# Transformer layer: softmax attention, linear attention and gated experts in sequence

A Trainium2 kernel in raw Bass, and a series of changes to it. Each change is traced through the code, then its result is given.

`build` runs three functions in turn, `softmax_attention`, `linear_attention` and `experts`, which pass `y2_d`, `z_d` and `r1_d` to one another through DRAM. Each function gives every engine its own program over 8 batches and overlaps neighbouring batches; the first function keeps three batches in flight as front, exponent and tail. Float32 operands are split into a high and a low float32r part, and `mm3` sums three matmuls of those parts in PSUM. In `softmax_attention`, GpSimd forms the two parts of the rotated queries and keys in `qk`, and SP copies them by DMA into the stacked buffers `qs` and `kp`, which alternate by batch. Within a function, order between engines and DMAs comes from counted semaphores: a wait in the batch programs names the total that must have been reached by that batch.

## The inputs

The reference program's inputs, by name, type and shape:

~~~text
L0_attn_x: float32 [8, 512, 256]
L0_attn_Wq: float32 [256, 1024]
L0_attn_Wk: float32 [256, 1024]
L0_attn_Wv: float32 [256, 1024]
L0_attn_proj: float32 [64, 64]
L0_attn_Wo: float32 [1024, 256]
L0_attn_bo: float32 [256]
L0_ffn_g1: float32 [256]
L0_ffn_g2: float32 [256]
L0_ffn_wq: float32 [256, 256]
L0_ffn_wk: float32 [256, 64]
L0_ffn_wv: float32 [256, 64]
L0_ffn_wo: float32 [256, 256]
L0_ffn_gate: float32 [256, 4]
L0_ffn_w1: float32 [4, 256, 768]
L0_ffn_w2: float32 [4, 768, 256]
L0_ffn_w3: float32 [4, 256, 768]
~~~

## The kernel

This version passes the check below. Parts that the changes do not touch are left out, as marked.

~~~python
from contextlib import ExitStack
import concourse.bass as bass
from concourse import mybir
F32 = mybir.dt.float32
F32R = mybir.dt.float32r
BF16 = mybir.dt.bfloat16
ALU = mybir.AluOpType
ACT = mybir.ActivationFunctionType
AX = mybir.AxisListType.X
P = 128
B, S, D = 8, 512, 256
NJ = S // P
KT = D // P
LN_EPS = 1e-5
RMS_EPS = 1.1920928955078125e-07
LIN_EPS = 1e-6
NH, NKV, HD = 16, 4, 16
NU = NH // 2
NQ = NH // 4
PARTS_Q = ((0, 0), (16, 1), (48, 0))
PARTS_K = ((0, 0), (16, 0), (48, 1))
SHIFT_ROW = 32
P_OFF = (0, 512, 1024, 896)
LH, LD = 16, 64
INNER = LH * LD
NP_ = LH // 2
PW = 2 * LD + 2
NE, HID = 4, 768
NM = HID // P
class Steps:
    def __init__(self, sem, per):
        self.sem, self.per, self.b, self.k = sem, per, 0, 0
    def start(self, b):
        self.b, self.k = b, 0
    def link(self, eng, ins):
        self.k += 1
        assert self.k <= self.per, "more steps than counted"
        ins.then_inc(self.sem, 1)
        eng.wait_ge(self.sem, self.b * self.per + self.k)
    def end(self):
        assert self.k == self.per, (self.k, self.per)
def first(b):
    return isinstance(b, int) and b == 0
def mm3(nc, out, lh, ll, rh, rl, start, stop):
    nc.tensor.matmul(out, lh, rh, start=start, stop=False)
    nc.tensor.matmul(out, lh, rl, start=False, stop=False)
    return nc.tensor.matmul(out, ll, rh, start=False, stop=stop)
def softmax_attention(nc, x, g1, wq, wk, wv, wo, ident_d, mask_d, cos_d, sin_d, y2_d):
    x_v = x.rearrange("b (j p) d -> b p j d", p=P)
    y2_v = y2_d.rearrange("b (j p) d -> b p j d", p=P)
    with ExitStack() as ctx:
        def sb(name, shape, dt=F32):
            return ctx.enter_context(nc.sbuf_tensor(name, shape, dt))
        def sem(name):
            return ctx.enter_context(nc.semaphore(name))
        ident = sb("ident", [P, P])
        identb = sb("identb", [P, P], BF16)
        maskM = sb("maskM", [P, P], BF16)
        maskE = sb("maskE", [P, P], BF16)
        cos = sb("cos", [P, S])
        sin = sb("sin", [P, S])
        g1c = sb("g1c", [P, KT])
        WQ, WK, WV = 2 * D, 4 * 64, NKV * HD
        wA = [sb(f"wA{i}", [P, KT, WQ + WK + WV], F32R) for i in range(2)]
        wO = [sb(f"wO{i}", [P, KT, D], F32R) for i in range(2)]
        zrow = sb("zrow", [2, 1, S])
        x_sb = sb("x_sb", [P, NJ, D])
        st = sb("st", [P, NJ, 6])
        mv = sb("mv", [P, NJ, 2])
        vin = sb("vin", [P, 2, NJ])
        inv = sb("inv", [P, 2, NJ])
        vt = sb("vt", [P, NJ])
        sc = sb("sc", [P, NJ])
        mhalf = sb("mhalf", [P, 2 * NJ])
        xr = sb("xr", [P, NJ, D])
        xrT = [sb(f"xrT{i}", [P, KT, S], F32R) for i in range(2)]
        rc = sb("rc", [P, 3, S])
        rs = sb("rs", [P, 3, S])
        raw = rc[:, 0:KT, :]
        mask = rs[:, 0, 0:P]
        qk = [sb(f"qk{i}", [P, 3, S], F32R) for i in range(2)]
        qs = [sb(f"qs{i}", [P, NU, S], F32R) for i in range(2)]
        kp = [sb(f"kp{i}", [P, 2, NKV, S], F32R) for i in range(2)]
        v32 = [sb(f"v32{i}", [P, NJ, NKV, 32]) for i in range(2)]
        negm = sb("negm", [P, NJ, P])
        negT = sb("negT", [NH, S], F32R)
        prob = sb("prob", [P, 2, 4, 1280])
        oT = sb("oT", [P, 2, S])
        rsum = sb("rsum", [P, NJ, 4])
        on2 = sb("on2", [P, NJ, D])
        o2T = [sb(f"o2T{i}", [P, KT, S], F32R) for i in range(2)]
        y2 = sb("y2", [P, NJ, D])
        ps = ctx.enter_context(nc.psum_tensor("ps", [P, 8, 512], F32))
        FRONT, MAXB, EXPB, PVB, TAILB = 0, 2, 4, 6, 7
        consts_loaded = sem("consts_loaded")
        weights_loaded = sem("weights_loaded")
        pool_prep = Steps(sem("pool_prep_step"), 1)
        dve_prep = Steps(sem("dve_prep_step"), 3)
        weights_ready = sem("weights_ready")
        zeros_ready = sem("zeros_ready")
        mask_turned = sem("mask_turned")
        x_loaded = sem("x_loaded")
        stats_ready = sem("stats_ready")
        roots_ready = sem("roots_ready")
        xr_ready = sem("xr_ready")
        ln_steps = Steps(sem("ln_step"), 6)
        front_psum = sem("front_psum")
        front_evac = sem("front_evac")
        front_hi = sem("front_hi")
        parts_ready = sem("parts_ready")
        parts_steps = Steps(sem("parts_step"), 6)
        stacked = sem("stacked")
        max_psum = sem("max_psum")
        max_evac = sem("max_evac")
        shift_loaded = sem("shift_loaded")
        exp_psum = sem("exp_psum")
        exp_done = sem("exp_done")
        pv_done = sem("pv_done")
        pv_evac = sem("pv_evac")
        ot_psum = sem("ot_psum")
        ot_recip = sem("ot_recip")
        ot_evac = sem("ot_evac")
        tail_psum = sem("tail_psum")
        tail_hi = sem("tail_hi")
        tail_evac = sem("tail_evac")
        y2_stored = sem("y2_stored")
        NF, NM_, NX, NT = 10, 6 * NU, 5 * NU, 4
        STACKS = NH * 3 + 2 + 2 * NKV * 3
        MUNITS = [(3, (0,)), (3, (1,)), (2, (0,)), (2, (1,)), (1, (0, 1)), (0, (0, 1))]
        XUNITS = [[(0, 0)], [(0, 1), (0, 3)], [(1, 0)], [(1, 1), (1, 3)], [(0, 2), (1, 2)]]
        def order(f, e, t):
            E = [("exp", u, k) for u in range(NU) for k in range(5)] if e is not None else []
            T = [("tail", k, 0) for k in range(NT)] if t is not None else []
            F = [("front", k, 0) for k in range(NF - 1)] if f is not None else []
            M = [("max", u, k) for u in range(NU) for k in range(6)] if f is not None else []
            out = []
            def exps(n):
                for _ in range(min(n, len(E))):
                    out.append(E.pop(0))
                    _, u, k = out[-1]
                    if k == 2 and u and u % 2 == 0:
                        out.append(("pv", u // 2 - 1, 0))
                    if k == 1 and u % 2 == 1 and u > 1:
                        out.append(("ot", u // 2 - 1, 0))
            while T:
                exps(3)
                out.append(T.pop(0))
            while F:
                exps(1)
                out.append(F.pop(0))
            while M:
                left = len(M)
                exps(1 if len(E) * 2 >= left or left % 2 else 0)
                out.append(M.pop(0))
            exps(len(E))
            if f is not None:
                out.append(("shift", 0, 0))
            if e is not None:
                out += [("pv", NQ - 1, 0), ("ot", NQ - 1, 0)]
            return out
        def sync_part(sp, f, e, t, par):
            if f is not None:
                if not first(f):
                    sp.wait_ge(xr_ready, NJ * f)
                sp.dma_start(x_sb[:], x_v[f]).then_inc(x_loaded, 16)
            if f is not None:
                q, k = qs[par][:].bitcast(F32), kp[par][:].bitcast(F32)
                if not (isinstance(f, int) and f < 2):
                    sp.wait_ge(exp_psum, NX * (f - 1))
                if first(f):
                    sp.wait_ge(zeros_ready, 1)
                for a in range(2):
                    r = 64 * a + SHIFT_ROW
                    sp.dma_start(q[r:r + 1, :, :], zrow[a:a + 1, :, :].broadcast_to([1, NU, S])).then_inc(stacked, 16)
                for T in range(2):
                    sp.wait_ge(parts_ready, 3 * f + 1 + T)
                    for v in range(8):
                        u, a = 4 * T + v // 2, v % 2
                        for r, h in PARTS_Q:
                            sp.dma_start(q[64 * a + r:64 * a + r + HD, u, :],
                                         qk[h][HD * v:HD * v + HD, T, :].bitcast(F32)).then_inc(stacked, 16)
                sp.wait_ge(parts_ready, 3 * f + 3)
                for a in range(2):
                    for g in range(NKV):
                        for r, h in PARTS_K:
                            at = 64 * a + HD * g
                            sp.dma_start(k[64 * a + r:64 * a + r + HD, a, g, :],
                                         qk[h][at:at + HD, 2, :].bitcast(F32)).then_inc(stacked, 16)
            if t is not None:
                sp.wait_ge(tail_evac, NT * t + NT)
                sp.dma_start(y2_v[t], y2[:]).then_inc(y2_stored, 16)
            if f is not None:
                sp.wait_ge(front_evac, NF * (f + 1))
                for a in range(2):
                    r = 64 * a + SHIFT_ROW
                    sp.dma_start(qs[par][r:r + 1, :, :].bitcast(F32), negT[NU * a:NU * a + NU, :].bitcast(F32)).then_inc(shift_loaded, 16)
        def pe_part(pe, f, e, t, par):
            for what, n, k in order(f, e, t):
                if what == "front":
                    bank = ps[:, FRONT + n % 2, :]
                    if not (first(f) and n < 2):
                        pe.wait_ge(front_evac, NF * f + n - 1)
                    if n < KT:
                        pe.wait_ge(xr_ready, NJ * f + NJ)
                        for j in range(NJ):
                            last = nc.tensor.transpose(bank[:, j * P:(j + 1) * P], xr[:, j, n * P:(n + 1) * P], ident[:])
                    elif n < 8:
                        if n == KT:
# ... lines 209 to 222 left out
                elif what == "max":
                    j, heads = MUNITS[k]
                    m = 6 * n + k
                    if m == 0:
                        pe.wait_ge(stacked, 16 * STACKS * (f + 1))
                    if not (first(f) and m < 2):
                        pe.wait_ge(max_evac, NM_ * f + m - 1)
# ... lines 230 to 294 left out
        def act_part(act, f, e, t, par):
            for what, n, k in order(f, e, t):
# ... lines 297 to 301 left out
                elif what == "exp":
# ... lines 303 to 311 left out
                    else:
                        o = prob[:, q % 2, s:s + 2, P_OFF[2]:P_OFF[2] + 256]
                        w = ps[:, EXPB + m % 2, :].rearrange("p (a q) -> p a q", a=2)
                    nc.scalar.activation(o, w, ACT.Exp, scale=HD ** -0.5).then_inc(exp_done, 1)
                elif what == "pv":
                    act.wait_ge(pv_done, NQ * e + n + 1)
# ... lines 318 to 325 left out
        def dve_part(dve, f, e, t, par):
            if f is not None:
                ln_steps.start(f)
                dve.wait_ge(x_loaded, 16 * (f + 1))
                for j in range(NJ - 1):
                    nc.vector.bn_stats(st[:, j, :], x_sb[:, j, :])
# ... lines 332 to 339 left out
                ln_steps.link(dve, nc.vector.tensor_tensor(vt[:], vt[:], var, ALU.mult))
                nc.vector.tensor_scalar(vin[:, 1, :], vt[:], RMS_EPS, None, ALU.add).then_inc(stats_ready, 1)
                dve.wait_ge(roots_ready, f + 1)
                ln_steps.link(dve, nc.vector.tensor_tensor(sc[:], inv[:, 0, :], inv[:, 1, :], ALU.mult))
# ... lines 344 to 346 left out
                for j in range(NJ):
                    nc.vector.tensor_scalar(xr[:, j, :], x_sb[:, j, :], mv[:, j, 0:1], sc[:, j:j + 1],
                                            ALU.subtract, ALU.mult).then_inc(xr_ready, 1)
            for what, n, k in order(f, e, t):
                bank = ps[:, FRONT + n % 2, :]
                if what == "front":
# ... lines 353 to 356 left out
                    elif n < 8:
                        T, rot = (n - 2) // 2, n % 2
                        dve.wait_ge(front_psum, NF * f + n + 1)
                        if rot == 0 and T == 0 and not first(f):
                            dve.wait_ge(parts_ready, 3 * f)
                        nc.vector.tensor_tensor((rs if rot else rc)[:, T, :], bank, (sin if rot else cos)[:],
                                                ALU.mult).then_inc(front_evac, 1)
# ... lines 364 to 370 left out
                elif what == "max":
# ... lines 372 to 380 left out
                    else:
                        dst = negm[:, j, heads[0] * NU + n:heads[0] * NU + n + 1]
                    nc.vector.tensor_reduce(dst, src, AX, ALU.max, negate=True).then_inc(max_evac, 1)
                elif what == "shift":
                    dve.wait_ge(front_psum, NF * (f + 1))
                    if not first(f):
                        dve.wait_ge(shift_loaded, 32 * f)
                    nc.vector.tensor_copy(negT[:], ps[0:NH, FRONT + 1, :]).then_inc(front_evac, 1)
                elif what == "ot":
                    dve.wait_ge(ot_psum, NQ * e + n + 1)
                    if n == 0 and t is not None:
                        dve.wait_ge(tail_psum, NT * t + KT)
                    o = ps[:, TAILB, :].rearrange("p (j s c) -> p j s c", j=NJ, s=4)
                    nc.vector.reciprocal(rsum[:], o[:, :, :, HD]).then_inc(ot_recip, 1)
                    dve.wait_ge(ot_recip, NQ * e + n + 1)
                    nc.vector.tensor_tensor(on2[:, :, n * 64:(n + 1) * 64].rearrange("p j (s c) -> p j s c", s=4),
                                            o[:, :, :, 0:HD], rsum[:].unsqueeze(3).broadcast_to([P, NJ, 4, HD]),
                                            ALU.mult).then_inc(ot_evac, 1)
                elif what == "tail":
                    if n < KT:
                        dve.wait_ge(tail_hi, KT * t + n + 1)
                        nc.vector.tensor_tensor(o2T[1][:, n, :], ps[:, TAILB, :], o2T[0][:, n, :].bitcast(F32),
                                                ALU.subtract).then_inc(tail_evac, 1)
                    else:
                        dve.wait_ge(tail_psum, NT * t + n + 1)
                        if n == KT and not first(t):
                            dve.wait_ge(y2_stored, 16 * t)
                        j = 2 * (n - KT)
                        nc.vector.tensor_copy(y2[:, j:j + 2, :],
                                              ps[:, TAILB, :].rearrange("p (j d) -> p j d", j=2)).then_inc(tail_evac, 1)
        def pool_part(pool, f, e, t, par):
            if f is None:
                return
            pool.wait_ge(stats_ready, f + 1)
            nc.gpsimd.tensor_tensor(inv[:].rearrange("p a j -> p (a j)"), vin[:].rearrange("p a j -> p (a j)"),
                                    mhalf[:], ALU.pow).then_inc(roots_ready, 1)
            parts_steps.start(f)
            for T in range(3):
                pool.wait_ge(front_evac, NF * f + 2 * T + 4)
                if T == 0 and not first(f):
                    pool.wait_ge(stacked, 16 * STACKS * f)
                parts_steps.link(pool, nc.gpsimd.tensor_tensor(qk[0][:, T, :], rc[:, T, :], rs[:, T, :], ALU.add))
                parts_steps.link(pool, nc.gpsimd.tensor_tensor(rc[:, T, :], rc[:, T, :], rs[:, T, :], ALU.add))
                nc.gpsimd.tensor_tensor(qk[1][:, T, :], rc[:, T, :], qk[0][:, T, :].bitcast(F32),
                                        ALU.subtract).then_inc(parts_ready, 1)
            parts_steps.end()
        def program(eng, part):
            part(eng, 0, None, None, 0)
            part(eng, 1, 0, None, 1)
            with eng.Fori(1, B // 2) as i:
                part(eng, 2 * i, 2 * i - 1, 2 * i - 2, 0)
                part(eng, 2 * i + 1, 2 * i, 2 * i - 1, 1)
            part(eng, None, B - 1, B - 2, 0)
            part(eng, None, None, B - 1, 1)
        block = ctx.enter_context(nc.Block())
        @block.sync
        def _(sp):
            sp.dma_start(ident[:], ident_d).then_inc(consts_loaded, 16)
            sp.dma_start(mask, mask_d).then_inc(consts_loaded, 16)
            sp.dma_start(cos[:], cos_d).then_inc(consts_loaded, 16)
            sp.dma_start(sin[:], sin_d).then_inc(consts_loaded, 16)
            sp.dma_start(g1c[:], g1.rearrange("(k p) -> p k", p=P), allow_slow_non_contiguous=True).then_inc(consts_loaded, 16)
            sp.dma_start(raw[:, :, 0:D], wq.rearrange("(k p) n -> p k n", p=P)).then_inc(weights_loaded, 16)
            sp.dma_start(raw[:, :, D:D + WV], wk.rearrange("(k p) n -> p k n", p=P)).then_inc(weights_loaded, 16)
            sp.dma_start(raw[:, :, D + WV:D + 2 * WV], wv.rearrange("(k p) n -> p k n", p=P)).then_inc(weights_loaded, 16)
            sp.dma_start(on2[:, 0:KT, :], wo.rearrange("(k p) n -> p k n", p=P)).then_inc(weights_loaded, 16)
            program(sp, sync_part)
            sp.wait_ge(y2_stored, 16 * B)
        @block.tensor
        def _(pe):
            pe.wait_ge(consts_loaded, 16 * 5)
            nc.tensor.transpose(ps[:, TAILB, 0:P], mask, ident[:]).then_inc(mask_turned, 1)
            pe.wait_ge(weights_ready, 2)
            pe.wait_ge(zeros_ready, 1)
            program(pe, pe_part)
        @block.scalar
        def _(act):
            program(act, act_part)
# ... lines 459 to 472 left out
        def _(dve):
# ... lines 474 to 484 left out
            q = raw[:, :, 0:D]
            def halves(ap):
                return ap.rearrange("p k (h c) -> p k h c", c=HD)
            for kt in range(KT):
# ... lines 489 to 520 left out
def linear_attention(nc, x, wq, wk, wv, proj, wo, bo, ident_d, y2_d, z_d, r1_d):
    def tiles(ap):
        return ap.rearrange("b (j p) d -> b p j d", p=P)
    x_v, y2_v, z_v, r1_v = map(tiles, (x, y2_d, z_d, r1_d))
    with ExitStack() as ctx:
        def sb(name, shape, dt=F32):
            return ctx.enter_context(nc.sbuf_tensor(name, shape, dt))
        def sem(name):
            return ctx.enter_context(nc.semaphore(name))
# ... lines 530 to 533 left out
        WQ, WK, WV = ([sb(f"{n}{i}", [P, KT, INNER], F32R) for i in range(2)] for n in ("WQ", "WK", "WV"))
        WO = [sb(f"WO{i}", [P, NP_, D], F32R) for i in range(2)]
# ... lines 536 to 553 left out
        ps = ctx.enter_context(nc.psum_tensor("ps2", [P, 8, 512], F32))
        RING, OTB, KVB, YB = 0, 2, 4, 7
# ... lines 556 to 589 left out
        NR = 16 + NP_ + KT
        NRD, NRA = 8 + NP_ + KT, 8
        NUM = [(KVB + i // 3, (i % 3) * PW) for i in range(NP_)]
# ... lines 593 to 602 left out
        def pe_turn(pe, n):
            for kt in range(KT):
                if not first(n):
                    ring_free(pe, n - 1, NR - KT + kt)
                if kt == 0:
                    pe.wait_ge(xn_ready, NJ * n + NJ)
                for j in range(NJ):
                    last = nc.tensor.transpose(ps[:, RING + kt, j * P:(j + 1) * P], xn[:, j, kt * P:(kt + 1) * P], ident[:])
                last.then_inc(ring_psum, 1)
# ... lines 612 to 640 left out
            def num(j):
                if j:
                    pe.wait_ge(num_evac, NJ * b + j)
                for p in range(NP_):
                    bank, at = NUM[p]
                    last = nc.tensor.matmul(ps[:, bank, at:at + PW], qf[:, p, j * P:(j + 1) * P], kvb[:, p, :],
                                            start=True, stop=True)
                last.then_inc(num_psum, 1)
            def turn(j):
                pe.wait_ge(num_evac, NJ * b + j + 1)
                for h in range(2):
                    if not (first(b) and j == 0):
                        pe.wait_ge(ot_evac, 2 * NJ * b + 2 * j + h - 1)
                    for p in range(4):
                        pp = 4 * h + p
                        last = nc.tensor.transpose(ps[:, OTB + h, p * P:(p + 1) * P], on[:, j % 2, pp * P:(pp + 1) * P], ident[:])
                    last.then_inc(ot_psum, 1)
            def out(j):
                pe.wait_ge(ot_evac, 2 * NJ * b + 2 * j + 2)
                if j % 2 == 0 and not (first(b) and j == 0):
                    pe.wait_ge(y_evac, 2 * b + j // 2)
                for p in range(NP_):
                    l = [oT[i][:, j % 2, p, :] for i in range(2)]
                    last = mm3(nc, ps[:, YB, (j % 2) * D:(j % 2 + 1) * D], *l, WO[0][:, p, :], WO[1][:, p, :],
                               p == 0, p == NP_ - 1)
                last.then_inc(y_psum, 1)
# ... lines 667 to 680 left out
        def act_turn(act, n):
            for kt in range(KT):
                act.wait_ge(ring_psum, NR * n + kt + 1)
                nc.scalar.copy(xnT[0][:, kt, :], ps[:, RING + kt, :]).then_inc(t_hi, 1)
# ... lines 685 to 716 left out
        def dve_norm(dve, n):
            ln_steps.start(n)
            dve.wait_ge(x_loaded, 16 * (n + 1))
            for j in range(NJ):
                last = nc.vector.bn_stats(st[:, j, :], x_sb[:, j, :])
            ln_steps.link(dve, last)
            nc.vector.memset(pad[:], 0.0)
            for j in range(NJ):
                last = nc.vector.bn_aggr(mv[:, j, :], st[:, j, :])
            ln_steps.link(dve, last)
            nc.vector.tensor_scalar(vin[:], mv[:, :, 1:2].rearrange("p j o -> p (j o)"), LN_EPS, None,
                                    ALU.add).then_inc(stats_ready, 1)
            ln_steps.end()
            dve.wait_ge(roots_ready, n + 1)
            if not first(n):
                dve.wait_ge(ring_psum, NR * (n - 1) + KT)
            for j in range(NJ):
                nc.vector.tensor_scalar(xn[:, j, :], x_sb[:, j, :], mv[:, j, 0:1], inv[:, j:j + 1],
                                        ALU.subtract, ALU.mult).then_inc(xn_ready, 1)
            dve.wait_ge(xn_ready, NJ * (n + 1))
            dve.wait_ge(y2_loaded, 16 * (n + 1))
            nc.vector.tensor_tensor(r1[:], r1[:], xn[:], ALU.add).then_inc(r1_ready, 1)
        def dve_turn(dve, n):
            for kt in range(KT):
                dve.wait_ge(t_hi, KT * n + kt + 1)
                nc.vector.tensor_tensor(xnT[1][:, kt, :], ps[:, RING + kt, :], xnT[0][:, kt, :].bitcast(F32),
                                        ALU.subtract).then_inc(ring_evac_dve, 1)
        def dve_part(dve, b, n):
            if not first(b):
                dve.wait_ge(kv_psum, b)
            for j in range(NJ):
                for h in range(2):
                    dve.wait_ge(ring_psum, NR * b + KT + 4 * j + h + 1)
                    nc.vector.tensor_scalar(kf[:, j, h * 512:(h + 1) * 512], ps[:, RING + h, :], 0.0, LIN_EPS,
                                            ALU.max, ALU.add).then_inc(ring_evac_dve, 1)
            if not first(b):
                dve.wait_ge(num_psum, NJ * b)
            for p in range(NP_):
                dve.wait_ge(ring_psum, NR * b + KT + 16 + p + 1)
                nc.vector.tensor_scalar(qf[:, p, :], ps[:, RING + p % 2, :], 0.0, LIN_EPS,
                                        ALU.max, ALU.add).then_inc(ring_evac_dve, 1)
            if n is not None:
                dve_norm(dve, n)
# ... lines 760 to 780 left out
            def low(j):
                for h in range(2):
                    dve.wait_ge(ot_hi, 2 * NJ * b + 2 * j + h + 1)
                    nc.vector.tensor_tensor(oT[1][:, j % 2, 4 * h:4 * h + 4, :],
                                            ps[:, OTB + h, :].rearrange("p (q c) -> p q c", c=P),
                                            oT[0][:, j % 2, 4 * h:4 * h + 4, :].bitcast(F32),
                                            ALU.subtract).then_inc(ot_evac, 1)
            def z(i):
                dve.wait_ge(y_psum, NJ * b + 2 * i + 2)
                dve.wait_ge(xb_ready, b + 1)
                nc.vector.tensor_tensor(xb[:, 2 * i:2 * i + 2, :], ps[:, YB, :].rearrange("p (j d) -> p j d", j=2),
                                        xb[:, 2 * i:2 * i + 2, :], ALU.add).then_inc(y_evac, 1)
            num(0)
            num(1)
# ... lines 795 to 805 left out
        def pool_norm(pool, n):
            pool.wait_ge(stats_ready, n + 1)
            nc.gpsimd.tensor_tensor(inv[:], vin[:], mhalf[:], ALU.pow).then_inc(roots_ready, 1)
        def pool_bias(pool, b):
            if not first(b):
                pool.wait_ge(z_stored, 16 * b)
            pool.wait_ge(x_loaded, 16 * (b + 1))
            nc.gpsimd.tensor_tensor(xb[:], x_sb[:], bob[:].unsqueeze(1).broadcast_to([P, NJ, D]),
                                    ALU.add).then_inc(xb_ready, 1)
        def pool_load(pool, n):
            if not first(n):
                pool.wait_ge(xb_ready, n)
                pool.wait_ge(xn_ready, NJ * n)
            pool.dma_start(x_sb[:], x_v[n]).then_inc(x_loaded, 16)
        def sync_load(sp, n):
            if not first(n):
                sp.wait_ge(r1_stored, 16 * n)
            sp.dma_start(r1[:], y2_v[n]).then_inc(y2_loaded, 16)
        def sync_part(sp, b, n):
            sp.wait_ge(r1_ready, b + 1)
            sp.dma_start(r1_v[b], r1[:]).then_inc(r1_stored, 16)
            if n is not None:
                sync_load(sp, n)
            sp.wait_ge(y_evac, 2 * (b + 1))
            sp.dma_start(z_v[b], xb[:]).then_inc(z_stored, 16)
        def program(eng, part):
            part(eng, 0, 1)
            with eng.Fori(1, B - 1) as b:
                part(eng, b, b + 1)
            part(eng, B - 1, None)
        block = ctx.enter_context(nc.Block())
        @block.sync
        def _(sp):
            sp.dma_start(ident[:], ident_d).then_inc(consts_loaded, 16)
            sp.dma_start(bob[:], bo.rearrange("(a d) -> a d", a=1).broadcast_to([P, D])).then_inc(consts_loaded, 16)
            sp.wait_ge(pblk_zero, 1)
            for a in range(2):
# ... lines 843 to 845 left out
            sp.dma_start(va[:, 0:2, :, :].rearrange("p j q c -> p (j q c)")[:, 0:KT * INNER].rearrange("p (k n) -> p k n", k=KT),
                         wv.rearrange("(k p) n -> p k n", p=P)).then_inc(w_loaded, 16)
            sp.dma_start(on[:].rearrange("p a n -> p (a n)").rearrange("p (k n) -> p k n", k=NP_),
                         wo.rearrange("(k p) n -> p k n", p=P)).then_inc(w_loaded, 16)
            sync_load(sp, 0)
            program(sp, sync_part)
# ... lines 852 to 901 left out
        def _(pool):
            nc.gpsimd.memset(pblk[:], 0.0).then_inc(pblk_zero, 1)
            nc.gpsimd.memset(mhalf[:], -0.5)
            nc.gpsimd.memset(kvb[:], 0.0)
# ... lines 906 to 911 left out
            pool.wait_ge(pool_lo_made, 2)
            nc.gpsimd.memset(va[:, :, :, P:PW].rearrange("p j q c -> p (j q) c"), 1.0).then_inc(zeros_ready, 1)
            pool_load(pool, 0)
            pool_norm(pool, 0)
            pool.wait_ge(consts_loaded, 16 * 4)
            pool_bias(pool, 0)
            def pool_part(pool, b, n):
                if n is not None:
                    pool_load(pool, n)
                    pool_norm(pool, n)
                    pool_bias(pool, n)
# ... lines 923 to 936 left out
def experts(nc, g2, gate, w1, w2, w3, ident_d, z_d, r1_d, out):
    def tiles(ap):
        return ap.rearrange("b (j p) d -> b p j d", p=P)
    z_v, r1_v, out_v = map(tiles, (z_d, r1_d, out))
    with ExitStack() as ctx:
        def sb(name, shape, dt=F32):
            return ctx.enter_context(nc.sbuf_tensor(name, shape, dt))
        def sem(name):
            return ctx.enter_context(nc.semaphore(name))
# ... lines 946 to 951 left out
        G = [sb(f"G{i}", [P, KT, NE], F32R) for i in range(2)]
        WC = KT * HID
# ... lines 954 to 965 left out
        NHR = 3
# ... lines 967 to 975 left out
        ps = ctx.enter_context(nc.psum_tensor("ps3", [P, 8, 512], F32))
        YB = 4
# ... lines 978 to 1006 left out
        NH_ = NE * NM
        def pe_turn(pe, n):
            if not first(n):
                pe.wait_ge(h_ready, NH_ * n)
            pe.wait_ge(xf_ready, NJ * (n + 1))
            for kt in range(KT):
                for j in range(NJ):
                    last = nc.tensor.transpose(ps[:, kt, j * P:(j + 1) * P], xf[:, j, kt * P:(kt + 1) * P], ident[:])
                last.then_inc(xt_psum, 1)
        def pe_gate(pe, n):
            pe.wait_ge(xt_lo, KT * (n + 1))
            for j in range(NJ):
                for kt in range(KT):
                    l = [xfT[i][:, kt, j * P:(j + 1) * P] for i in range(2)]
                    last = mm3(nc, ps[:, 2, j * NE:(j + 1) * NE], *l, G[0][:, kt, :], G[1][:, kt, :],
                               kt == 0, kt == KT - 1)
            last.then_inc(gate_psum, 1)
# ... lines 1024 to 1037 left out
            def down(i):
                e, m = divmod(i, NM)
                pe.wait_ge(h_lo, NH_ * b + i + 1)
                if m == 0 and not (first(b) and e == 0):
                    pe.wait_ge(y_evac, NE * b + e)
                for j in range(NJ):
                    l = [hT[h][:, i % NHR, j * P:(j + 1) * P] for h in range(2)]
                    last = mm3(nc, ps[:, YB + j, 0:D], *l, W2[0][:, e, m, :], W2[1][:, e, m, :], m == 0, m == NM - 1)
                last.then_inc(y_used, 1)
# ... lines 1047 to 1056 left out
        def act_turn(act, n):
            for kt in range(KT):
                act.wait_ge(xt_psum, KT * n + kt + 1)
                nc.scalar.copy(xfT[0][:, kt, :], ps[:, kt, :]).then_inc(xt_hi, 1)
        def act_gate(act, n):
            act.wait_ge(lmax_ready, n + 1)
            nc.scalar.activation(le[:], lg[:], ACT.Exp).then_inc(le_ready, 1)
# ... lines 1064 to 1083 left out
        def dve_norm(dve, n):
            n_steps.start(n)
            dve.wait_ge(r1_loaded, 16 * (n + 1))
            for j in range(NJ):
                last = nc.vector.bn_stats(st[:, j, :], r1[:, j, :])
            n_steps.link(dve, last)
            nc.vector.memset(pad[:], 0.0)
            for j in range(NJ):
                last = nc.vector.bn_aggr(mv[:, j, :], st[:, j, :])
            n_steps.link(dve, last)
            mean, var = (mv[:, :, i:i + 1].rearrange("p j o -> p (j o)") for i in range(2))
            n_steps.link(dve, nc.vector.tensor_tensor(ms[:], mean, mean, ALU.mult))
            nc.vector.scalar_tensor_tensor(out=ms[:], in0=ms[:], scalar=RMS_EPS, in1=var,
                                           op0=ALU.add, op1=ALU.add).then_inc(ms_ready, 1)
            n_steps.end()
            dve.wait_ge(roots_ready, n + 1)
            if not first(n):
                dve.wait_ge(xt_psum, KT * n)
            for j in range(NJ):
                nc.vector.tensor_scalar(xf[:, j, :], r1[:, j, :], inv[:, j:j + 1], None, ALU.mult).then_inc(xf_ready, 1)
        def dve_turn(dve, n):
            for kt in range(KT):
                dve.wait_ge(xt_hi, KT * n + kt + 1)
                nc.vector.tensor_tensor(xfT[1][:, kt, :], ps[:, kt, :], xfT[0][:, kt, :].bitcast(F32),
                                        ALU.subtract).then_inc(xt_lo, 1)
        def dve_gate(dve, n):
            def wide(ap):
                return ap.unsqueeze(2).broadcast_to([P, NJ, NE])
            s = gate_steps
# ... lines 1113 to 1138 left out
        def dve_part(dve, b, n):
            def weigh(e):
                if e == 0:
                    dve.wait_ge(comb_ready, b + 1)
                    dve.wait_ge(acc_ready, b + 1)
                else:
                    dve.wait_ge(y_evac, NE * b + e)
                dve.wait_ge(y_used, NH_ * b + NM * (e + 1))
                for j in range(NJ):
                    last = nc.vector.scalar_tensor_tensor(out=acc[:, j, :], in0=ps[:, YB + j, 0:D], scalar=comb[:, j, e:e + 1],
                                                          in1=acc[:, j, :], op0=ALU.mult, op1=ALU.add)
                last.then_inc(y_evac, 1)
            for i in range(NH_):
                dve.wait_ge(silu_done, NH_ * b + i + 1)
                if i >= 2:
                    dve.wait_ge(h_lo, NH_ * b + i - 1)
                elif not first(b):
                    dve.wait_ge(h_lo, NH_ * b - 1 + i)
                nc.vector.tensor_tensor(h32[:, i % 2, :], sl[:, i % 2, :], ps[:, 2 * (i % 2) + 1, :],
                                        ALU.mult).then_inc(h_ready, 1)
                if i % NM == 1 and i > NM:
                    weigh(i // NM - 1)
                if i == 12 and n is not None:
                    dve_norm(dve, n)
            if n is not None:
                dve_turn(dve, n)
            weigh(NE - 1)
            if n is not None:
                dve_gate(dve, n)
        def pool_norm(pool, n):
            pool.wait_ge(ms_ready, n + 1)
            nc.gpsimd.tensor_tensor(inv[:], ms[:], mhalf[:], ALU.pow).then_inc(roots_ready, 1)
        def pool_part(pool, b, n):
            if n is not None:
                pool_load(pool, n)
            for i in range(NH_):
                pool.wait_ge(h_hi, NH_ * b + i + 1)
                nc.gpsimd.tensor_tensor(hT[1][:, i % NHR, :], h32[:, i % 2, :], hT[0][:, i % NHR, :].bitcast(F32),
                                        ALU.subtract).then_inc(h_lo, 1)
                if i == 11 and n is not None:
                    pool_norm(pool, n)
            if n is not None:
                pool_acc(pool, n)
        def pool_acc(pool, n):
            pool.wait_ge(z_loaded, 16 * (n + 1))
            pool.wait_ge(r1_loaded, 16 * (n + 1))
            nc.gpsimd.tensor_tensor(acc, acc, r1, ALU.add).then_inc(acc_ready, 1)
        def pool_load(pool, n):
            if not first(n):
                pool.wait_ge(acc_ready, n)
                pool.wait_ge(xf_ready, NJ * n)
            pool.dma_start(r1, r1_v[n]).then_inc(r1_loaded, 16)
        def sync_part(sp, b, n):
            sp.wait_ge(y_evac, NE * (b + 1))
            sp.dma_start(out_v[b], acc).then_inc(out_stored, 16)
            sp.wait_ge(out_stored, 16 * (b + 1))
            if n is not None:
                sp.dma_start(acc, z_v[n]).then_inc(z_loaded, 16)
        def program(eng, part):
            part(eng, 0, 1)
            with eng.Fori(1, B - 1) as b:
                part(eng, b, b + 1)
            part(eng, B - 1, None)
        CH = [(e, k) for e in range(NE) for k in range(3)]
        def chunk(i):
            return work[:, (i % 3) * WC:(i % 3 + 1) * WC]
        block = ctx.enter_context(nc.Block())
        @block.sync
        def _(sp):
            sp.dma_start(ident[:], ident_d).then_inc(consts_loaded, 16)
            sp.dma_start(g2c[:], g2.rearrange("(k p) -> p k", p=P), allow_slow_non_contiguous=True).then_inc(consts_loaded, 16)
            sp.dma_start(graw[:], gate.rearrange("(k p) e -> p k e", p=P)).then_inc(consts_loaded, 16)
# ... lines 1211 to 1220 left out
        def _(pe):
            pe.wait_ge(consts_loaded, 16 * 3)
            pe.wait_ge(w_split, len(CH))
            pe_turn(pe, 0)
            pe_gate(pe, 0)
            program(pe, pe_part)
        @block.scalar
        def _(act):
            act_turn(act, 0)
            act_gate(act, 0)
            program(act, act_part)
        @block.gpsimd
        def _(pool):
            nc.gpsimd.memset(mhalf[:], -0.5).then_inc(zeros_ready, 1)
            pool.wait_ge(zeros_ready, 1)
            pool.wait_ge(w_split, len(CH))
            pool_load(pool, 0)
            pool_norm(pool, 0)
            pool_acc(pool, 0)
            program(pool, pool_part)
        @block.vector
        def _(dve):
# ... lines 1243 to 1251 left out
            for i, (e, k) in enumerate(CH):
                dve.wait_ge(w_loaded[i % 3], 16 * (i // 3 + 1))
                if k < 2:
                    w = (W1, W3)[k]
                    src = chunk(i).rearrange("p (k n) -> p k n", n=HID)
                    for kt in range(KT):
                        last = nc.vector.tensor_scalar(w[0][:, e, kt, :], src[:, kt, :], g2c[:, kt:kt + 1], None, ALU.mult)
                    hi_steps.link(dve, last)
                    for kt in range(KT):
                        last = nc.vector.scalar_tensor_tensor(out=w[1][:, e, kt, :], in0=src[:, kt, :],
                                                              scalar=g2c[:, kt:kt + 1], in1=w[0][:, e, kt, :].bitcast(F32),
                                                              op0=ALU.mult, op1=ALU.subtract)
                else:
                    src = chunk(i).rearrange("p (k n) -> p k n", n=D)
                    hi_steps.link(dve, nc.vector.tensor_copy(W2[0][:, e, :, :], src))
                    last = nc.vector.tensor_tensor(W2[1][:, e, :, :], src, W2[0][:, e, :, :].bitcast(F32), ALU.subtract)
                last.then_inc(w_split, 1)
            dve_norm(dve, 0)
            dve_turn(dve, 0)
            dve_gate(dve, 0)
            program(dve, dve_part)
_INS = ['L0_attn_x', 'L0_attn_Wq', 'L0_attn_Wk', 'L0_attn_Wv', 'L0_attn_proj', 'L0_attn_Wo', 'L0_attn_bo',
        'L0_ffn_g1', 'L0_ffn_g2', 'L0_ffn_wq', 'L0_ffn_wk', 'L0_ffn_wv', 'L0_ffn_wo', 'L0_ffn_gate',
        'L0_ffn_w1', 'L0_ffn_w2', 'L0_ffn_w3']
def build(nc, t, out):
    y2_d = nc.dram_tensor("y2_scratch", (B, S, D), F32).ap()
    z_d = nc.dram_tensor("z_scratch", (B, S, D), F32).ap()
    r1_d = nc.dram_tensor("r1_scratch", (B, S, D), F32).ap()
    softmax_attention(nc, t['L0_attn_x'], t['L0_ffn_g1'], t['L0_ffn_wq'], t['L0_ffn_wk'], t['L0_ffn_wv'],
                      t['L0_ffn_wo'], t['ident'], t['mask'], t['cos'], t['sin'], y2_d)
    linear_attention(nc, t['L0_attn_x'], t['L0_attn_Wq'], t['L0_attn_Wk'], t['L0_attn_Wv'], t['L0_attn_proj'],
                     t['L0_attn_Wo'], t['L0_attn_bo'], t['ident'], y2_d, z_d, r1_d)
    experts(nc, t['L0_ffn_g2'], t['L0_ffn_gate'], t['L0_ffn_w1'], t['L0_ffn_w2'], t['L0_ffn_w3'], t['ident'],
            z_d, r1_d, out)
def constants():
    import numpy as np
    q, k = np.arange(P)[:, None], np.arange(P)[None, :]
    inv_freq = (np.float32(1.0) / np.float32(10000.0) ** (np.arange(0, HD, 2, dtype=np.float32) / np.float32(HD)))
    angle = (np.arange(S, dtype=np.float32)[:, None] * inv_freq.astype(np.float32)[None, :]).astype(np.float32)
    angle = np.tile(np.concatenate([angle, angle], axis=-1).T, (P // HD, 1))
    return {
        'ident': np.eye(P, dtype=np.float32),
        'mask': np.where(k > q, np.float32(-1e30), np.float32(0.0)).astype(np.float32),
        'cos': np.ascontiguousarray(np.cos(angle), dtype=np.float32),
        'sin': np.ascontiguousarray(np.sin(angle), dtype=np.float32),
    }
def kernel(**inputs):
# ... lines 1299 to 1304 left out
    t = {n[3:]: nc.dram_tensor(n, a.shape, mybir.dt.from_np(a.dtype), kind="ExternalInput").ap()
         for n, a in arrays.items()}
    out = nc.dram_tensor("out", (B, S, D), F32, kind="ExternalOutput").ap()
# ... lines 1308 to 1311 left out
~~~

## The check

Each version is built for the chip and then run in the instruction-level simulator with its race detector on. The run must end, and the outputs must be finite and agree with the reference within bounds. A version can fail by a data race (a PSUM bank conflict among them), a semaphore race, a deadlock, NaN or inf, wrong values, a read of memory that it has not written, or a refusal by the build. The simulator fills memory that was never written with NaN and refuses most reads of bytes that still belong to an earlier tile.

## Change 1, to the kernel above

This one passes the check and is taken as given; a later change starts from it.

~~~diff
--- before.py
+++ after.py
@@ -109,6 +109,7 @@
         front_hi = sem("front_hi")
         parts_ready = sem("parts_ready")
         parts_steps = Steps(sem("parts_step"), 6)
+        parts_stored = sem("parts_stored")
         stacked = sem("stacked")
         max_psum = sem("max_psum")
         max_evac = sem("max_evac")
~~~

## Change 2, to the kernel above

~~~diff
--- before.py
+++ after.py
@@ -125,7 +125,7 @@
         tail_evac = sem("tail_evac")
         y2_stored = sem("y2_stored")
         NF, NM_, NX, NT = 10, 6 * NU, 5 * NU, 4
-        STACKS = NH * 3 + 2 + 2 * NKV * 3
+        STACKS = 1 + 2 * 3 + 2 * 3
         MUNITS = [(3, (0,)), (3, (1,)), (2, (0,)), (2, (1,)), (1, (0, 1)), (0, (0, 1))]
         XUNITS = [[(0, 0)], [(0, 1), (0, 3)], [(1, 0)], [(1, 1), (1, 3)], [(0, 2), (1, 2)]]
         def order(f, e, t):
~~~

The change sets `STACKS`, the number of DMAs per batch that the waits on `stacked` count, to 13 instead of 74. Two things are to be checked: whether `sync_part` issues exactly `STACKS` DMAs on `stacked` per batch, and whether the waits in `pe_part` and `pool_part` pass only after every copy into `qs` and `kp`, and out of `qk`, has landed.

`sync_part` puts these DMAs on `stacked` in each batch: 2 copies of `zrow`; 2 values of `T` by 8 of `v` by 3 entries of `PARTS_Q`, 48 copies; and 2 values of `a` by 4 of `g` by 3 entries of `PARTS_K`, 24 copies. That is 74 DMAs and 1184 counts. `STACKS` is 1 + 6 + 6 = 13, or 208 counts.

In batch 0, `pe.wait_ge(stacked, 16 * STACKS * (f + 1))` asks for 208. After the first `parts_ready` wait SP issues all 24 copies of `T` = 0 with no wait on `stacked` between them, so, with the two `zrow` copies, 26 DMAs can be in flight on the semaphore together. The Trainium skill's DMA page says that such DMAs fill each other's counts. The first 13 can make 208, and so can a different set, so the wait names no set of landed copies, and no key copy has to be in `kp`.

`pool.wait_ge(stacked, 16 * STACKS * f)` is short too, which exposes `qk`. It first runs in batch 1, whose front items the tensor engine issues after its batch 0 wait, so the tensor engine's wait is met first.

Verdict: it fails with a semaphore race.

Result: the version failed with a semaphore race.

~~~text
SemaphoreRace: PE (I-554) waits for semaphore $117 stacked >= 208, which can be met by SP (I-63) (incremented it to 16), SP (I-64) (incremented it to 32), SP (I-66) (incremented it to 48), SP (I-67) (incremented it to 64), SP (I-68) (incremented it to 80), SP (I-69) (incremented it to 96), SP (I-70) (incremented it to 112), SP (I-71) (incremented it to 128), SP (I-72) (incremented it to 144), SP (I-73) (incremented it to 160), SP (I-74) (incremented it to 176), SP (I-75) (incremented it to 192), SP (I-76) (incremented it to 208) and also by SP (I-67) (incremented it to 64), SP (I-68) (incremented it to 80), SP (I-69) (incremented it to 96), SP (I-70) (incremented it to 112), SP (I-71) (incremented it to 128), SP (I-72) (incremented it to 144), SP (I-73) (incremented it to 160), SP (I-74) (incremented it to 176), SP (I-75) (incremented it to 192), SP (I-76) (incremented it to 208), SP (I-77) (incremented it to 224), SP (I-78) (incremented it to 240), SP (I-79) (incremented it to 256): on hardware the wait may pass after either.
~~~

## Change 3, to the kernel above

~~~diff
--- before.py
+++ after.py
@@ -411,6 +411,9 @@
         def pool_part(pool, f, e, t, par):
             if f is None:
                 return
+            if not first(f):
+                pool.wait_ge(xr_ready, NJ * f)
+            pool.dma_start(x_sb[:], x_v[f]).then_inc(x_loaded, 16)
             pool.wait_ge(stats_ready, f + 1)
             nc.gpsimd.tensor_tensor(inv[:].rearrange("p a j -> p (a j)"), vin[:].rearrange("p a j -> p (a j)"),
                                     mhalf[:], ALU.pow).then_inc(roots_ready, 1)
~~~

The change makes `pool_part` of `softmax_attention` wait on `xr_ready` and issue a DMA of batch `f` into `x_sb` that increments `x_loaded` by 16. Two things are to be checked: whether all writes to `x_sb` are ordered against one another and against the reads in `dve_part`, and whether `x_loaded` reaching `16 * (f + 1)` means that batch `f` has fully landed.

`sync_part` keeps its own `sp.dma_start(x_sb[:], x_v[f]).then_inc(x_loaded, 16)`, and `pool_part` now issues the same transfer from the Pool queue. For `f` = 0, `first(f)` skips the `xr_ready` wait on both sides. Neither function waits on `x_loaded`, and Pool issues its DMA before its wait on `stats_ready`. The Trainium skill's DMA page says that the ordering a kernel author has between two DMAs is a wait on the earlier one's completion semaphore. Two whole writes of `x_sb` are therefore unordered in batch 0, which is a data race.

`x_loaded` now rises by 32 in each batch, while `dve.wait_ge(x_loaded, 16 * (f + 1))` counts 16. In batch 0 the 16 can be a mixture of both transfers. In batch 1 the threshold of 32 is already reached by the two loads of batch 0, so `bn_stats` can read old data on a chip. These are further faults, in the count; the two writes collide in batch 0 whatever the vector engine waits for.

Verdict: it fails with a data race.

Result: the version failed with a data race.

~~~text
RaceCondition: Single-core race (core 0)
WRITE(x_sb) without proper synchronization with prior op WRITE(x_sb) that updates x_loaded to 16, but this WRITE only waited on x_loaded >= 0. Both are SDMA packets (numbered per (queue, engine) ring, over the whole run, in the order their producers registered them): prior is packets on HWDGE queue of SP (qSPDynamicHW) engines 0,1,2,3,4,5,6,7,8,9,10,11,12,13,14,15 (#9 on engine 0); current is packets on SWDGE queue 0 (qPoolDynamic) engines 0,1,2,3,4,5,6,7,8,9,10,11,12,13,14,15 (#0 on engine 0): different DMA queues, and nothing but a waited semaphore orders packets across queues. Remedy: wait  [cut]
[cut]
~~~

## Change 4, on top of change 1

~~~diff
--- before.py
+++ after.py
@@ -45,9 +45,10 @@
     nc.tensor.matmul(out, lh, rh, start=start, stop=False)
     nc.tensor.matmul(out, lh, rl, start=False, stop=False)
     return nc.tensor.matmul(out, ll, rh, start=False, stop=stop)
-def softmax_attention(nc, x, g1, wq, wk, wv, wo, ident_d, mask_d, cos_d, sin_d, y2_d):
+def softmax_attention(nc, x, g1, wq, wk, wv, wo, ident_d, mask_d, cos_d, sin_d, qk_d, y2_d):
     x_v = x.rearrange("b (j p) d -> b p j d", p=P)
     y2_v = y2_d.rearrange("b (j p) d -> b p j d", p=P)
+    qk_v = qk_d.rearrange("h (T p) t -> p T h t", p=P)
     with ExitStack() as ctx:
         def sb(name, shape, dt=F32):
             return ctx.enter_context(nc.sbuf_tensor(name, shape, dt))
@@ -78,7 +79,7 @@
         rs = sb("rs", [P, 3, S])
         raw = rc[:, 0:KT, :]
         mask = rs[:, 0, 0:P]
-        qk = [sb(f"qk{i}", [P, 3, S], F32R) for i in range(2)]
+        qk = sb("qk", [P, 2, 3, S], F32R)
         qs = [sb(f"qs{i}", [P, NU, S], F32R) for i in range(2)]
         kp = [sb(f"kp{i}", [P, 2, NKV, S], F32R) for i in range(2)]
         v32 = [sb(f"v32{i}", [P, NJ, NKV, 32]) for i in range(2)]
@@ -126,7 +127,7 @@
         tail_evac = sem("tail_evac")
         y2_stored = sem("y2_stored")
         NF, NM_, NX, NT = 10, 6 * NU, 5 * NU, 4
-        STACKS = NH * 3 + 2 + 2 * NKV * 3
+        STACKS = 1 + 2 * 3 + 2 * 3
         MUNITS = [(3, (0,)), (3, (1,)), (2, (0,)), (2, (1,)), (1, (0, 1)), (0, (0, 1))]
         XUNITS = [[(0, 0)], [(0, 1), (0, 3)], [(1, 0)], [(1, 1), (1, 3)], [(0, 2), (1, 2)]]
         def order(f, e, t):
@@ -161,32 +162,24 @@
             return out
         def sync_part(sp, f, e, t, par):
             if f is not None:
-                if not first(f):
-                    sp.wait_ge(xr_ready, NJ * f)
-                sp.dma_start(x_sb[:], x_v[f]).then_inc(x_loaded, 16)
-            if f is not None:
                 q, k = qs[par][:].bitcast(F32), kp[par][:].bitcast(F32)
+                for T in range(3):
+                    sp.wait_ge(parts_ready, 3 * f + 1 + T)
+                    sp.dma_start(qk_v[:, T, :, :], qk[:, :, T, :].bitcast(F32)).then_inc(parts_stored, 16)
                 if not (isinstance(f, int) and f < 2):
                     sp.wait_ge(exp_psum, NX * (f - 1))
                 if first(f):
                     sp.wait_ge(zeros_ready, 1)
+                sp.dma_start(q[SHIFT_ROW:SHIFT_ROW + 65:64, :, :],
+                             zrow[:].broadcast_to([2, NU, S])).then_inc(stacked, 16)
+                sp.wait_ge(parts_stored, 16 * 3 * (f + 1))
                 for a in range(2):
-                    r = 64 * a + SHIFT_ROW
-                    sp.dma_start(q[r:r + 1, :, :], zrow[a:a + 1, :, :].broadcast_to([1, NU, S])).then_inc(stacked, 16)
-                for T in range(2):
-                    sp.wait_ge(parts_ready, 3 * f + 1 + T)
-                    for v in range(8):
-                        u, a = 4 * T + v // 2, v % 2
-                        for r, h in PARTS_Q:
-                            sp.dma_start(q[64 * a + r:64 * a + r + HD, u, :],
-                                         qk[h][HD * v:HD * v + HD, T, :].bitcast(F32)).then_inc(stacked, 16)
-                sp.wait_ge(parts_ready, 3 * f + 3)
-                for a in range(2):
-                    for g in range(NKV):
-                        for r, h in PARTS_K:
-                            at = 64 * a + HD * g
-                            sp.dma_start(k[64 * a + r:64 * a + r + HD, a, g, :],
-                                         qk[h][at:at + HD, 2, :].bitcast(F32)).then_inc(stacked, 16)
+                    for r, h in PARTS_Q:
+                        src = qk_d[h, 0:NH * HD, :].rearrange("(u a c) t -> a c u t", a=2, c=HD)
+                        sp.dma_start(q[64 * a + r:64 * a + r + HD, :, :], src[a]).then_inc(stacked, 16)
+                    for r, h in PARTS_K:
+                        src = qk_d[h, NH * HD:(NH + NKV) * HD, :].rearrange("(g c) t -> c g t", c=HD)
+                        sp.dma_start(k[64 * a + r:64 * a + r + HD, a, :, :], src).then_inc(stacked, 16)
             if t is not None:
                 sp.wait_ge(tail_evac, NT * t + NT)
                 sp.dma_start(y2_v[t], y2[:]).then_inc(y2_stored, 16)
@@ -412,6 +405,9 @@
         def pool_part(pool, f, e, t, par):
             if f is None:
                 return
+            if not first(f):
+                pool.wait_ge(xr_ready, NJ * f)
+            pool.dma_start(x_sb[:], x_v[f]).then_inc(x_loaded, 16)
             pool.wait_ge(stats_ready, f + 1)
             nc.gpsimd.tensor_tensor(inv[:].rearrange("p a j -> p (a j)"), vin[:].rearrange("p a j -> p (a j)"),
                                     mhalf[:], ALU.pow).then_inc(roots_ready, 1)
@@ -419,10 +415,10 @@
             for T in range(3):
                 pool.wait_ge(front_evac, NF * f + 2 * T + 4)
                 if T == 0 and not first(f):
-                    pool.wait_ge(stacked, 16 * STACKS * f)
-                parts_steps.link(pool, nc.gpsimd.tensor_tensor(qk[0][:, T, :], rc[:, T, :], rs[:, T, :], ALU.add))
+                    pool.wait_ge(parts_stored, 16 * 3 * f)
+                parts_steps.link(pool, nc.gpsimd.tensor_tensor(qk[:, 0, T, :], rc[:, T, :], rs[:, T, :], ALU.add))
                 parts_steps.link(pool, nc.gpsimd.tensor_tensor(rc[:, T, :], rc[:, T, :], rs[:, T, :], ALU.add))
-                nc.gpsimd.tensor_tensor(qk[1][:, T, :], rc[:, T, :], qk[0][:, T, :].bitcast(F32),
+                nc.gpsimd.tensor_tensor(qk[:, 1, T, :], rc[:, T, :], qk[:, 0, T, :].bitcast(F32),
                                         ALU.subtract).then_inc(parts_ready, 1)
             parts_steps.end()
         def program(eng, part):
@@ -1275,11 +1271,12 @@
         'L0_ffn_g1', 'L0_ffn_g2', 'L0_ffn_wq', 'L0_ffn_wk', 'L0_ffn_wv', 'L0_ffn_wo', 'L0_ffn_gate',
         'L0_ffn_w1', 'L0_ffn_w2', 'L0_ffn_w3']
 def build(nc, t, out):
+    qk_d = nc.dram_tensor("qk_scratch", (2, 3 * P, S), F32).ap()
     y2_d = nc.dram_tensor("y2_scratch", (B, S, D), F32).ap()
     z_d = nc.dram_tensor("z_scratch", (B, S, D), F32).ap()
     r1_d = nc.dram_tensor("r1_scratch", (B, S, D), F32).ap()
     softmax_attention(nc, t['L0_attn_x'], t['L0_ffn_g1'], t['L0_ffn_wq'], t['L0_ffn_wk'], t['L0_ffn_wv'],
-                      t['L0_ffn_wo'], t['ident'], t['mask'], t['cos'], t['sin'], y2_d)
+                      t['L0_ffn_wo'], t['ident'], t['mask'], t['cos'], t['sin'], qk_d, y2_d)
     linear_attention(nc, t['L0_attn_x'], t['L0_attn_Wq'], t['L0_attn_Wk'], t['L0_attn_Wv'], t['L0_attn_proj'],
                      t['L0_attn_Wo'], t['L0_attn_bo'], t['ident'], y2_d, z_d, r1_d)
     experts(nc, t['L0_ffn_g2'], t['L0_ffn_gate'], t['L0_ffn_w1'], t['L0_ffn_w2'], t['L0_ffn_w3'], t['ident'],
~~~

The change stores `qk` to a DRAM scratch `qk_d`, fills `qs` and `kp` from it with fewer DMAs, and moves the `x_sb` load to `pool_part`. Two things are to be checked: whether each batch's loads from `qk_d` finish before the next batch's stores overwrite it, and whether the rows of `qk_d` read for each half `a` hold the values `qs` and `kp` need.

SP starts batch `f` with three stores into `qk_d` and waits for `16 * 3 * (f + 1)` on `parts_stored` before its 12 loads, so all rows have landed. With one `zrow` copy that makes 13 DMAs on `stacked`, equal to `STACKS`. The tensor engine waits for all of them at its first `max` item. `order` puts `shift` after `max`, and SP leaves batch `f` past `sp.wait_ge(front_evac, NF * (f + 1))`, whose tenth count is the `shift` copy. The next stores follow the landed loads. `pool.wait_ge(parts_stored, 16 * 3 * f)` protects `qk`, and Pool alone loads `x_sb`, behind `xr_ready` in every batch after the first.

`qk_v` places `qk[p, h, T]` at row 128T + p. The version it starts from read 128T + 16v + c with v = 2(u - 4T) + a, which is 32u + 16a + c, exactly what `"(u a c) t -> a c u t"` selects. Query head 2u + a uses key head u // 2 for either `a`, so both halves need head `g`. It lies at 256 + 16g + c, the row formerly read for `a` = 0.

Verdict: it passes the check.

Result: the version passed the check.
